# A change to a kernel

A Trainium2 kernel in raw Bass. Each change is traced through the code before it is run; then its result is given, and at the end why.

## The inputs

From the reference program:

~~~python
kernel_name = 'mk_lm_tower_d2_tok_ids256_r4_342f4c'
~~~

The reference program's inputs, by name, type and shape:

~~~text
x: int32 [32, 256]
L0_tok_W: float32 [50257, 64]
L0_attn_ln_g: float32 [64]
L0_attn_ln_b: float32 [64]
L0_attn_Wp: float32 [64, 64]
L0_attn_bp: float32 [64]
L0_attn_Wcf: float32 [64, 64]
L0_attn_bcf: float32 [64]
L0_attn_Wcb: float32 [64, 64]
L0_attn_bcb: float32 [64]
L0_attn_Wdbc_f: float32 [64, 48]
L0_attn_Wdt_f: float32 [16, 64]
L0_attn_bdt_f: float32 [64]
L0_attn_Alog_f: float32 [64, 16]
L0_attn_D_f: float32 [64]
L0_attn_Wdbc_b: float32 [64, 48]
L0_attn_Wdt_b: float32 [16, 64]
L0_attn_bdt_b: float32 [64]
L0_attn_Alog_b: float32 [64, 16]
L0_attn_D_b: float32 [64]
L0_ffn_router_w: float32 [8, 64]
L0_ffn_w1: float32 [8, 64, 64]
L0_ffn_b1: float32 [8, 64]
L0_ffn_w2: float32 [8, 64, 64]
L0_ffn_b2: float32 [8, 64]
L1_attn_ln_gamma: float32 [64]
L1_attn_ln_beta: float32 [64]
L1_attn_W_qkv: float32 [768, 64]
L1_attn_W_gate: float32 [256, 64]
L1_attn_b_gate: float32 [256]
L1_attn_W_final: float32 [64, 256]
L1_attn_b_final: float32 [64]
L1_ffn_weight: float32 [1, 8, 64, 64]
L1_ffn_proj_w: float32 [8, 64]
L1_ffn_proj_b: float32 [8]
L1_ffn_scale: float32 [1, 1, 64]
~~~

## The kernel

This version passes the check below. Parts that the changes do not touch are left out, as marked.

~~~python
from contextlib import ExitStack
import concourse.bass as bass
from concourse import mybir
F32 = mybir.dt.float32
BF16 = mybir.dt.bfloat16
I32 = mybir.dt.int32
U16 = mybir.dt.uint16
ALU = mybir.AluOpType
ACT = mybir.ActivationFunctionType
AX = mybir.AxisListType
P = 128
D = 64
SEQ = 256
BATCH = 32
GROUPS = 8
N = 512
TILES = 8
STATES = 16
DT_RANK = 16
EXPERTS = 8
HEADS = 8
HEAD_DIM = 32
EPS = 1e-5
STATE0, STATE_DT = 44, 2.5
ATT0, ATT_DT = 2, 1.7
ATT1 = ATT0 + ATT_DT * 34
BIN0, BIN_DT = ATT1 + 8, 0.7
PREP0 = 58
TAIL0 = 126
END = BIN0 + 15 + BIN_DT * (D + 2) + 1
SOFTPLUS_CAP = 40.0
RING = 3
RING_S = 4
_WIDTHS = [
# ... lines 35 to 45 left out
NCONST = _at
class Signal:
    def __init__(self, sem, per, seed=0):
        self.sem, self.per, self.seed = sem, per, seed
    def __call__(self, g, k):
        return self.sem, g * self.per + (k + self.seed)
def weave(*stages):
    at = [(next(s), i) for i, s in enumerate(stages)]
    while at:
        slot, i = min(at)
        at.remove((slot, i))
        following = next(stages[i], None)
        if following is not None:
            at.append((max(following, slot), i))
def iterations(fori, scan, experts, attention):
    weave(scan(0))
    weave(scan(1), experts(0))
    with fori(2, GROUPS) as i:
        weave(scan(i), experts(i - 1), attention(i - 2))
    weave(experts(GROUPS - 1), attention(GROUPS - 2))
    weave(attention(GROUPS - 1))
def not_first(g):
    return not isinstance(g, int) or g > 0
def bcast(ap, n):
    p, m = ap.shape
    return ap.unsqueeze(2).to_broadcast([p, m, n])
def build_tower(nc, table, ids, consts, selectors, ones_sel, w_exp, out):
    with ExitStack() as ctx:
        def sb(name, shape, dt=F32):
            return ctx.enter_context(nc.sbuf_tensor(name, shape, dt))
        signals = {}
        def sig(name, per, seed=0):
            s = Signal(ctx.enter_context(nc.semaphore(name)), per, seed)
            signals[name] = s
            return s
        cst = sb("cst", [P, NCONST])
        def C(name, i=0, w=None, rows=P):
            at, width = COL[name]
            w = width if w is None else w
            return cst[0:rows, at + i * w:at + (i + 1) * w]
# ... lines 86 to 89 left out
        idx_all = sb("idx_all", [P, (GROUPS + 1) * TILES], I32)
        idx = sb("idx", [P, TILES], I32)
        negA = sb("negA", [P, 2 * STATES])
        Wdt = sb("Wdt", [P, 2, P])
        half_bg = sb("half_bg", [P, 2])
        half_Wf = sb("half_Wf", [P, 2, D])
        emb = sb("emb", [P, N])
        hM = sb("hM", [P, N])
        hB = sb("hB", [P, N])
        stM = sb("stM", [P, 8, TILES])
        z1 = sb("z1", [P, N])
        um = sb("um", [P, 2, N])
        u = sb("u", [P, 2, N])
        r1 = um[0:96, :, :].rearrange("p j n -> p (j n)")
        SX = sb("SX", [96, 2, 2 * N], BF16)
# ... lines 105 to 108 left out
        hs = sb("hs", [P, 2, N])
        hi, mid = (bx[0:96, j, :].bitcast(BF16) for j in range(2))
        pC = sb("pC", [P, RING, N])
        xnF = pC[:, 0, :]
        xcM, sqM = pC[:, 1, :], pC[:, 2, :]
        xlM, xnM = sqM, xcM
        acc = sb("acc", [P, 2, N])
        th, sy, mF = pC, bx, hs[:, 0, :]
        hR = sb("hR", [P, N])
        xcR, sqR = sb("xcR", [P, N]), sb("sqR", [P, N])
        xR, xnR = sqR, xcR
        stR = sb("stR", [P, 8, TILES])
        aF = sb("aF", [P, N])
        nF = sb("nF", [P, N])
        rt = sb("rt", [P, 7, TILES * EXPERTS])
        rs8 = sb("rs8", [P, 9, TILES])
        comb = sb("comb", [P, TILES * EXPERTS])
        cT = nF[0:16, :]
# ... lines 127 to 138 left out
        nmx = sb("nmx", [P, RING_S, 2])
        rsum = sb("rsum", [P, RING_S, 2])
        rinv = sb("rinv", [P, RING_S, 2])
        prob = sb("prob", [P, RING_S, 2, SEQ])
        vs = sb("vs", [P, RING_S, 2, HEAD_DIM])
        xb = xcS[:, 0:N // 2].bitcast(BF16)
        G = xcS[0:96, N // 2:N].bitcast(BF16)
        sg = prob[:, :, 0, :].bitcast(BF16)
        outT = hS
        banks = [ctx.enter_context(nc.psum_tensor(f"ps{i}", [P, N], F32)) for i in range(8)]
        mb, eb, bb = ([b[:, :] for b in x] for x in (banks[0:2], banks[2:4], banks[4:8]))
        loaded = sig("loaded", 0)
        prepared = sig("prepared", 0)
        emb_landed = sig("emb_landed", 16 * TILES)
        idx_copied = sig("idx_copied", 1)
        emb_used = sig("emb_used", 1)
        chain_m, chain_e, chain_s = sig("chain_m", 3), sig("chain_e", 24), sig("chain_s", 2)
        ln_xc = [sig(f"ln_xc{i}", 1) for i in range(4)]
        ln_sq = [sig(f"ln_sq{i}", 1) for i in range(4)]
        ln_var = [sig(f"ln_var{i}", 1) for i in range(4)]
        ln_rs = [sig(f"ln_rs{i}", 6 if i in (0, 2) else 2) for i in range(4)]
        xl_ready = sig("xl_ready", 1)
        xn_ready = sig("xn_ready", 1)
        hM_ready = sig("hM_ready", 1)
        xnT_ready = sig("xnT_ready", 1)
        xnF_ready = sig("xnF_ready", 1)
        z1p_ready = sig("z1p_ready", 1)
        z1_ready = sig("z1_ready", 1)
        upre_ready = sig("upre_ready", 2)
# ... lines 168 to 192 left out
        h1_ready = sig("h1_ready", 1)
# ... lines 194 to 240 left out
        hR_done = sig("hR_done", 1)
        out_ready = sig("out_ready", 1)
        stored = sig("stored", 16, seed=16)
        LOADS = 5
        PREP_V = 3 + 3 + 8 * 6 + 1
        PREPARED = 1 + 1 + PREP_V
        block = ctx.enter_context(nc.Block())
        @block.sync
        def _(sp):
            sp.dma_start(idx_all[:, :], ids).then_inc(loaded.sem, 16)
            sp.dma_start(cst[:, :], consts).then_inc(loaded.sem, 16)
            sp.dma_start(sel[:, :, :].bitcast(U16), selectors).then_inc(loaded.sem, 16)
            sp.dma_start(ones_w[:, :, :].bitcast(U16), ones_sel).then_inc(loaded.sem, 16)
            sp.dma_start(kz[0:96, 0:8, :], w_exp).then_inc(loaded.sem, 16)
            sp.sem_inc(stored.sem, 16)
            def scan(g):
                yield 0
            def experts(g):
                yield 80
                for i in range(4):
                    sp.wait_ge(*pjA_done(g, 4 + i + 1))
                    if not_first(g):
                        sp.wait_ge(*sc_ready(g - 1, 32))
                    for r in range(4):
                        rows = slice(32 * r, 32 * r + 32)
                        sp.dma_start(kz[rows, 4 * i + r, :], kF[rows, i, :]).then_inc(kz_landed.sem, 16)
            def attention(g):
                yield END + 3
                sp.wait_ge(*out_ready(g, 1))
                start = g * P
                sp.dma_start(out[bass.ds(start, P), :], outT[:, :]).then_inc(stored.sem, 16)
            iterations(sp.Fori, scan, experts, attention)
            sp.wait_ge(*stored(GROUPS, 0))
            sp.wait_ge(*emb_landed(GROUPS + 1, 0))
        @block.gpsimd
        def _(pool):
            def gather(k):
                pool.indirect_dma_start(emb[:, k * D:(k + 1) * D], None, table,
                                        bass.IndirectOffsetOnAxis(ap=idx[:, k:k + 1], axis=0)
                                        ).then_inc(emb_landed.sem, 16)
            def root(g, i, st):
                var, rs, t, v2, r2 = (st[:, j, :] for j in range(1, 6))
                done = ln_rs[i]
                pool.wait_ge(*ln_var[i](g, 1))
                pool.tensor_tensor(t, var, C("eps64"), ALU.add).then_inc(done.sem, 1)
                pool.wait_ge(*done(g, 1))
                pool.tensor_tensor(rs, t, C("mhalf"), ALU.pow).then_inc(done.sem, 1)
                if done.per == 6:
                    pool.wait_ge(*done(g, 2))
                    pool.tensor_tensor(t, rs, rs, ALU.mult).then_inc(done.sem, 1)
                    pool.wait_ge(*done(g, 3))
                    pool.tensor_tensor(v2, t, var, ALU.mult).then_inc(done.sem, 1)
                    pool.wait_ge(*done(g, 4))
                    pool.tensor_tensor(v2, v2, C("eps"), ALU.add).then_inc(done.sem, 1)
                    pool.wait_ge(*done(g, 5))
                    pool.tensor_tensor(r2, v2, C("mhalf"), ALU.pow).then_inc(done.sem, 1)
            def normalise_again(g, i, xn, x, st):
                def tiles(ap):
                    return ap.rearrange("p (k d) -> p k d", k=TILES)
                pool.wait_ge(*ln_rs[i](g, 6))
                return pool.tensor_tensor(tiles(xn), tiles(x), bcast(st[:, 5, :], D), ALU.mult)
            pool.wait_ge(loaded.sem, 16 * LOADS)
            pool.tensor_copy(idx[:, :], idx_all[:, 0:TILES]).then_inc(idx_copied.sem, 1)
            pool.wait_ge(idx_copied.sem, 1)
            for k in range(TILES):
                gather(k)
            def scan(g):
                yield 0
                pool.wait_ge(*emb_landed(g, 16 * TILES))
                pool.wait_ge(*emb_used(g, 1))
                pool.tensor_copy(idx[:, :], idx_all[:, bass.ds(g * TILES + TILES, TILES)]).then_inc(idx_copied.sem, 1)
                yield 4.5
                pool.wait_ge(*idx_copied(g, 2))
                root(g, 0, stM)
                yield 8
                pool.wait_ge(*xl_ready(g, 1))
                normalise_again(g, 0, xnM, xlM, stM).then_inc(xn_ready.sem, 1)
                yield 10
                pool.tensor_tensor(hM[:, :], hM[:, :], xlM, ALU.add).then_inc(hM_ready.sem, 1)
                for k in range(TILES):
                    yield 14 + 3 * k
                    gather(k)
                yield STATE0 + 4
                pool.wait_ge(*delta_ready(g, 2))
                pool.tensor_tensor(du[:, 1, :], delta[:, 1, :], u[:, 1, :], ALU.mult).then_inc(du_b_ready.sem, 1)
                for d in range(2):
                    for n in range(STATES):
                        k = d * STATES + n
                        yield STATE0 + STATE_DT * k + 2.5
                        if n == 0:
                            pool.wait_ge(*acc_init(g, d + 1))
                        pool.wait_ge(*p_done(g, k + 1))
                        if n:
                            pool.wait_ge(*acc_done(g, k))
                        pool.tensor_tensor(acc[:, d, :], acc[:, d, :], pC[:, k % RING, :], ALU.add
                                           ).then_inc(acc_done.sem, 1)
            def experts(g):
                yield 4.5
                root(g, 1, stR)
                yield 10
                pool.wait_ge(*xm_ready(g, 1))
                pool.tensor_tensor(hR[:, :], hR[:, :], xR[:, :], ALU.add).then_inc(hm_ready.sem, 1)
                yield PREP0 + 4
                root(g, 2, stR)
                yield PREP0 + 8
                pool.wait_ge(*xa_ready(g, 1))
                normalise_again(g, 2, xnR[:, :], xR[:, :], stR).then_inc(xaa_ready.sem, 1)
                yield PREP0 + 9
                pool.tensor_tensor(hR[:, :], hR[:, :], xR[:, :], ALU.add).then_inc(hR_done.sem, 1)
            def attention(g):
                yield 0
                pool.wait_ge(*pjV_done(g, 4))
                for w in range(32):
                    sb_, a, r = w // 8, w // 4 % 2, w % 4
                    s, b = divmod(sb_, 2)
                    h = 4 * b + r
                    yield ATT0 + ATT_DT * w + 3.2
                    pool.wait_ge(*exp_done(g, 2 * w + 2))
                    if w >= RING_S:
                        pool.wait_ge(*ot_done(g, w - RING_S + 1))
                    pool.tensor_tensor(rinv[:, w % RING_S, :], rsum[:, w % RING_S, :], C("mone"), ALU.pow
                                       ).then_inc(rinv_ready.sem, 1)
                    pool.wait_ge(*rinv_ready(g, w + 1))
                    v = vT[:, 2 * s + a, :].rearrange("p (c m) -> p c m", c=2)[:, :, h * HEAD_DIM:(h + 1) * HEAD_DIM]
                    pool.tensor_tensor(vs[:, w % RING_S, :, :], v, bcast(rinv[:, w % RING_S, :], HEAD_DIM), ALU.mult
                                       ).then_inc(vs_ready.sem, 1)
                yield BIN0 + 4
                root(g, 3, stS)
            iterations(pool.Fori, scan, experts, attention)
        @block.tensor
        def _(pe):
            def flip(dst, src):
                for k in range(4):
                    i = pe.transpose(dst[:, k * P:(k + 1) * P], src[:, k * P:(k + 1) * P], ident)
                return i
            def mm(dst, lhsT, rhs, start=True, stop=True):
                return pe.matmul(dst, lhsT, rhs, start=start, stop=stop)
            def scan(g):
                yield 13.5
                pe.wait_ge(*xn_ready(g, 1))
                flip(mb[0], xnM).then_inc(xnT_ready.sem, 1)
                yield 16.5
                pe.wait_ge(*xnF_ready(g, 1))
                mm(mb[1], C("Wp"), xnF).then_inc(z1p_ready.sem, 1)
                for d in range(2):
                    yield 19 + d
                    if d == 0:
                        pe.wait_ge(*z1_ready(g, 1))
                    mm(mb[d], C("Wc", d, 128), z1[:, :]).then_inc(upre_ready.sem, 1)
                for d in range(2):
                    yield 27 + 5 * d
                    if d:
                        pe.wait_ge(*r1_ready(g, 1))
                    else:
                        pe.wait_ge(*u_ready(g, 2))
                    for j in range(2):
                        i = mm(mb[j][0:96, :], C("Wx", 2 * d + j, 96), u[:, d, :])
                    i.then_inc(xp_ready.sem, 1)
                for d in range(2):
                    yield 36.5 + d
                    pe.wait_ge(*r1_ready(g, 2))
                    mm(mb[d], Wdt[:, d, :], u[:, d, :]).then_inc(dpre_ready.sem, 1)
                for k in range(2 * STATES):
                    d, n = divmod(k, STATES)
                    yield STATE0 + STATE_DT * k - (1.7 if k else 1)
                    if k == 0:
                        pe.wait_ge(*delta_ready(g, 2))
                    else:
                        pe.wait_ge(*bx_done(g, k))
                    if n == 0:
                        pe.wait_ge(*sx_ready(g, d + 1))
                    mm(mb[0], sel[:, n, :], SX[:, d, 0:N]).then_inc(b_ready.sem, 1)
                    yield STATE0 + STATE_DT * k
                    if k:
                        pe.wait_ge(*p_done(g, k))
                    mm(mb[1], sel[:, n, :], SX[:, d, N:2 * N]).then_inc(c_ready.sem, 1)
                yield TAIL0 + 3
                pe.wait_ge(*m_ready(g, 1))
                flip(mb[0], mF).then_inc(mT_ready.sem, 1)
            def experts(g):
                def hidden(v):
                    if v == 1:
                        pe.wait_ge(*ls_ready(g, 1))
                    if v >= 2:
                        pe.wait_ge(*ge_ready(g, v - 1))
                    mm(eb[v % 2], C("W1", v, 128), aF[:, :]).then_inc(hp_ready.sem, 1)
                def spread(v):
                    ep, s = divmod(v, 2)
# ... lines 429 to 500 left out
            def attention(g):
# ... lines 502 to 543 left out
                pe.wait_ge(*xfF_ready(g, 2))
                mm(bb[1][0:96, :], C("proj"), aS[:, :]).then_inc(gp_ready.sem, 1)
                def expand(w):
                    if w >= 3:
                        pe.wait_ge(*sg_ready(g, w - 2))
                    o = 16 * (w % 4) + w // 4
                    mm(bb[w % 3], Wt[:, o, :], G).then_inc(w_ready.sem, 1)
                def reduce(w):
                    q, j = w % 4, w // 4
# ... lines 553 to 569 left out
            mm(mb[0][:, 0:P], C("dt_in", 0, 128, 32), C("dt_out", 0, 128, 32))
            mm(mb[1][:, 0:P], C("dt_in_b", 0, 128, 32), C("dt_out", 1, 128, 32)).then_inc(prepared.sem, 1)
            pe.wait_ge(prepared.sem, PREPARED)
            iterations(pe.Fori, scan, experts, attention)
        @block.scalar
        def _(act):
            def square(g, i, dst, src):
                act.wait_ge(*ln_xc[i](g, 1))
                act.activation(dst, src, ACT.Square).then_inc(ln_sq[i].sem, 1)
            def softplus_log(g, i):
                act.wait_ge(*um_ready(g, i + 1))
                act.activation(um[:, i % 2, :], um[:, i % 2, :], ACT.Exp).then_inc(se_ready.sem, 1)
                act.wait_ge(*se_ready(g, i + 1))
                act.activation(um[:, i % 2, :], um[:, i % 2, :], ACT.Ln, bias=1.0).then_inc(sl_ready.sem, 1)
            def scan(g):
                yield 0
                act.preload_act_table_set("natural_log_exp_and_others")
                yield 2.5
                square(g, 0, sqM, xcM)
                yield 15
                act.wait_ge(*xnT_ready(g, 1))
                act.activation(xnF, mb[0], ACT.Identity, bias=C("ln_b"), scale=C("ln_g")
                               ).then_inc(xnF_ready.sem, 1)
                yield 18
                act.wait_ge(*z1p_ready(g, 1))
                act.activation(z1[:, :], mb[1], ACT.Identity, bias=C("bp")).then_inc(z1_ready.sem, 1)
                for d in range(2):
                    yield 22.5 + 1.5 * d
                    softplus_log(g, d)
                for d in range(2):
                    yield 28.5 + 5 * d
                    act.wait_ge(*xp_ready(g, d + 1))
                    for j in range(2):
                        i = act.activation(hi[:, j * N:(j + 1) * N], mb[j][0:96, :], ACT.Copy)
                    i.then_inc(hi_ready.sem, 1)
                    yield 31.5 + 5 * d
                    act.wait_ge(*r1_ready(g, d + 1))
                    act.activation(mid, r1, ACT.Copy).then_inc(mid_ready.sem, 1)
                for d in range(2):
                    yield 39 + 1.5 * d
                    softplus_log(g, 2 + d)
                for k in range(2 * STATES):
                    d, n = divmod(k, STATES)
                    yield STATE0 + STATE_DT * k - 2
                    if n == 0:
                        act.wait_ge(*delta_ready(g, d + 1))
                    if n >= RING:
                        act.wait_ge(*h_done(g, k - RING + 1))
                    cols = slice(1, SEQ) if d == 0 else slice(0, SEQ - 1)
                    src = delta[:, d, :].rearrange("p (a t) -> p a t", a=2)[:, :, cols]
                    dst = dA[:, d, n % RING, :].rearrange("p (a t) -> p a t", a=2)[:, :, cols]
                    act.activation(dst, src, ACT.Exp, scale=negA[:, k:k + 1]).then_inc(dA_ready.sem, 1)
                yield TAIL0
                act.wait_ge(*acc_done(g, 2 * STATES))
                for d, src in enumerate((acc[:, 0, :], acc[:, 1, :], z1[:, :])):
                    act.activation(th[:, d, :], src, ACT.Tanh, scale=0.5).then_inc(th_ready.sem, 1)
            def experts(g):
                yield 2.5
                square(g, 1, sqR[:, :], xcR[:, :])
                yield 10.5
                act.wait_ge(*xmT_ready(g, 1))
                act.activation(aF[:, :], eb[0], ACT.Copy).then_inc(xmF_ready.sem, 1)
                def hidden():
                    for v in range(8):
# ... lines 634 to 645 left out
                act.wait_ge(*mo_mm(g, 8))
                act.activation(aF[:, :], eb[1], ACT.Copy).then_inc(moF_ready.sem, 1)
                yield PREP0 + 2
                square(g, 2, sqR[:, :], xcR[:, :])
                yield PREP0 + 9.5
                act.wait_ge(*xaT_ready(g, 1))
                act.activation(aF[:, :], eb[0], ACT.Copy).then_inc(xaF_ready.sem, 1)
                yield PREP0 + 14.5
                act.wait_ge(*xaT_ready(g, 2))
# ... lines 655 to 672 left out
            def attention(g):
                for w in range(32):
                    yield ATT0 + ATT_DT * w + 2
                    act.wait_ge(*nmx_ready(g, w + 1))
                    if w >= RING_S:
                        act.wait_ge(*ot_done(g, w - RING_S + 1))
                    for c in range(2):
                        act.activation(prob[:, w % RING_S, c, :], bb[w % 3][:, c * SEQ:(c + 1) * SEQ], ACT.Exp,
                                       bias=nmx[:, w % RING_S, c:c + 1], accum_out=rsum[:, w % RING_S, c:c + 1]
                                       ).then_inc(exp_done.sem, 1)
                yield ATT1 + 4
                act.wait_ge(*fo_ready(g, 1))
                act.activation(aS[:, :], bb[0], ACT.Identity, bias=C("bf")).then_inc(foF_ready.sem, 1)
                yield BIN0 + 2
                square(g, 3, sqS[:, :], xcS[:, :])
                yield BIN0 + 10.5
                act.wait_ge(*xfT_ready(g, 1))
                act.activation(aS[:, :], bb[0], ACT.Copy).then_inc(xfF_ready.sem, 1)
                act.activation(xb, bb[0], ACT.Sign).then_inc(xfF_ready.sem, 1)
                for w in range(D):
                    yield BIN0 + 15.5 + BIN_DT * w
                    act.wait_ge(*w_ready(g, w + 1))
                    if w >= RING_S:
                        act.wait_ge(*red_done(g, w - RING_S + 1))
                    act.activation(sg[:, w % RING_S, :], bb[w % 3], ACT.Sign).then_inc(sg_ready.sem, 1)
                yield END
                act.wait_ge(*red_done(g, D))
                act.activation(aS[:, :], bb[3], ACT.Identity, bias=0.0, scale=C("scale")).then_inc(yF_ready.sem, 1)
            act.wait_ge(loaded.sem, 16 * LOADS)
            act.activation(negA[:, :], C("Alog"), ACT.Exp).then_inc(prepared.sem, 1)
            act.wait_ge(prepared.sem, PREPARED)
            iterations(act.Fori, scan, experts, attention)
        @block.vector
        def _(dve):
            tt, ts, stt, red = dve.tensor_tensor, dve.tensor_scalar, dve.scalar_tensor_tensor, dve.tensor_reduce
            steps = {}
            def link(chain, g, ins):
                steps[chain] = steps.get(chain, 0) % chain.per + 1
                ins.then_inc(chain.sem, 1)
                dve.wait_ge(*chain(g, steps[chain]))
            def tiles(ap):
                return ap.rearrange("p (k d) -> p k d", k=TILES)
            def centre(chain, g, i, h, xc, st):
                link(chain, g, red(st[:, 0, :], tiles(h), AX.X, ALU.add))
                stt(tiles(xc), bcast(st[:, 0, :], D), -1.0 / D, tiles(h), ALU.mult, ALU.add).then_inc(ln_xc[i].sem, 1)
            def square_sum(g, i, sq, st):
                dve.wait_ge(*ln_sq[i](g, 1))
                red(st[:, 1, :], tiles(sq), AX.X, ALU.add).then_inc(ln_var[i].sem, 1)
            def normalise(g, i, x, xc, st):
                dve.wait_ge(*ln_rs[i](g, 2))
                return stt(tiles(x), tiles(xc), float(D) ** 0.5, bcast(st[:, 2, :], D), ALU.mult, ALU.mult)
            def clip(g, i, x, src, bias):
                ts(x, src, bias, None, ALU.add).then_inc(lin_ready.sem, 1)
                dve.wait_ge(*lin_ready(g, i + 1))
                ts(um[:, i % 2, :], x, SOFTPLUS_CAP, None, ALU.min).then_inc(um_ready.sem, 1)
            def softplus(g, i, x):
                dve.wait_ge(*sl_ready(g, i + 1))
                return tt(x, x, um[:, i % 2, :], ALU.max)
            def scan(g):
                def weigh_b(k):
                    d = k // STATES
                    dve.wait_ge(*b_ready(g, k + 1))
                    dve.wait_ge(*(du_b_ready if d else du_f_ready)(g, 1))
                    tt(bx[:, k % 2, :], du[:, d, :], mb[0], ALU.mult).then_inc(bx_done.sem, 1)
                yield 0
                dve.wait_ge(*emb_landed(g, 16 * TILES))
                if not_first(g):
                    dve.wait_ge(*h1_ready(g - 1, 1))
                tt(hM[:, :], emb[:, :], C("pe"), ALU.add).then_inc(emb_used.sem, 1)
                yield 1
                dve.wait_ge(*emb_used(g, 1))
                centre(chain_m, g, 0, hM[:, :], xcM, stM)
                yield 4
                square_sum(g, 0, sqM, stM)
                yield 7
                normalise(g, 0, xlM, xcM, stM).then_inc(xl_ready.sem, 1)
                for d in range(2):
                    yield 21 + 1.5 * d
                    dve.wait_ge(*upre_ready(g, d + 1))
                    clip(g, d, u[:, d, :], mb[d], C("bc", d, 1))
                for d in range(2):
                    yield 24.5 + 1.5 * d
                    softplus(g, d, u[:, d, :]).then_inc(u_ready.sem, 1)
                dve.wait_ge(*u_ready(g, 2))
                for d in range(2):
                    yield 30 + 5 * d
                    dve.wait_ge(*hi_ready(g, d + 1))
                    if d:
                        dve.wait_ge(*sx_ready(g, 1))
                    for j in range(2):
                        i = stt(r1[:, j * N:(j + 1) * N], hi[:, j * N:(j + 1) * N], C("n1", rows=96),
                                mb[j][0:96, :], ALU.mult, ALU.add)
                    i.then_inc(r1_ready.sem, 1)
                    yield 33 + 5 * d
                    dve.wait_ge(*r1_ready(g, d + 1))
                    dve.wait_ge(*mid_ready(g, d + 1))
                    stt(SX[:, d, :], mid, C("n2", rows=96), r1, ALU.mult, ALU.add).then_inc(sx_ready.sem, 1)
                for d in range(2):
                    yield 38 + d
                    if d == 0:
                        dve.wait_ge(*sx_ready(g, 2))
                    dve.wait_ge(*dpre_ready(g, d + 1))
                    clip(g, 2 + d, delta[:, d, :], mb[d], C("bdt", d, 1))
                yield 40.5
                for d in range(2):
                    ts(acc[:, d, :], u[:, d, :], C("Dskip", d, 1), None, ALU.mult).then_inc(acc_init.sem, 1)
                for d in range(2):
                    yield 41.5 + d
                    softplus(g, 2 + d, delta[:, d, :]).then_inc(delta_ready.sem, 1)
                dve.wait_ge(*delta_ready(g, 1))
                tt(du[:, 0, :], delta[:, 0, :], u[:, 0, :], ALU.mult).then_inc(du_f_ready.sem, 1)
                yield STATE0
                weigh_b(0)
                for k in range(2 * STATES):
# ... lines 787 to 795 left out
                    yield STATE0 + STATE_DT * k + 1.8
                    dve.wait_ge(*c_ready(g, k + 1))
                    dve.wait_ge(*h_done(g, k + 1))
                    if k == 2:
                        dve.wait_ge(*hM_ready(g, 1))
                    if k >= RING:
                        dve.wait_ge(*acc_done(g, k - RING + 1))
                    tt(pC[:, k % RING, :], hs[:, k % 2, :], mb[1], ALU.mult).then_inc(p_done.sem, 1)
                yield TAIL0 + 2
                dve.wait_ge(*acc_done(g, 2 * STATES))
                dve.wait_ge(*th_ready(g, 3))
                dve.wait_ge(*z1_ready(g, 1))
                stt(sy[:, 0, :], th[:, 0, :], 1.0, acc[:, 0, :], ALU.add, ALU.mult)
                link(chain_m, g, stt(sy[:, 1, :], th[:, 1, :], 1.0, acc[:, 1, :], ALU.add, ALU.mult))
                stt(th[:, 2, :], th[:, 2, :], 1.0, z1[:, :], ALU.add, ALU.mult)
                link(chain_m, g, tt(sy[:, 0, :], sy[:, 0, :], sy[:, 1, :], ALU.add))
                stt(mF, sy[:, 0, :], 0.25, th[:, 2, :], ALU.mult, ALU.mult).then_inc(m_ready.sem, 1)
                yield TAIL0 + 5
                dve.wait_ge(*mT_ready(g, 1))
                dve.wait_ge(*hM_ready(g, 1))
                tt(hB[:, :], hM[:, :], mb[0], ALU.add).then_inc(h1_ready.sem, 1)
            def experts(g):
                e8 = EXPERTS
                def t3(j):
                    return rt[:, j, :].rearrange("p (k e) -> p k e", e=e8)
                yield 0.2
                dve.wait_ge(*h1_ready(g, 1))
                if not_first(g):
                    dve.wait_ge(*hS_ready(g - 1, 1))
                link(chain_e, g, dve.tensor_copy(hR[:, :], hB[:, :]))
                yield 1
                centre(chain_e, g, 1, hR[:, :], xcR[:, :], stR)
                yield 4
                square_sum(g, 1, sqR[:, :], stR)
                yield 7.5
                normalise(g, 1, xR[:, :], xcR[:, :], stR).then_inc(xm_ready.sem, 1)
                mx, sm, ri, m1, i1, m2, i2, dn, rd = (rs8[:, j, :] for j in range(9))
                logits = eb[1][:, 0:TILES * e8].rearrange("p (k e) -> p k e", e=e8)
# ... lines 834 to 836 left out
                link(chain_e, g, red(mx, logits, AX.X, ALU.max))
                tt(t3(0), logits, bcast(mx, e8), ALU.subtract).then_inc(ls_ready.sem, 1)
                yield 16
                dve.wait_ge(*le_ready(g, 1))
# ... lines 841 to 887 left out
            def attention(g):
                def row_max(w):
                    dve.wait_ge(*sc_ready(g, w + 1))
                    red(nmx[:, w % RING_S, :], bb[w % 3].rearrange("p (c t) -> p c t", c=2), AX.X, ALU.max,
                        negate=True).then_inc(nmx_ready.sem, 1)
                yield 0
                dve.wait_ge(*hR_done(g, 1))
                if not_first(g):
                    dve.wait_ge(*stored(g, 0))
                dve.tensor_copy(hS[:, :], hR[:, :]).then_inc(hS_ready.sem, 1)
                for w in range(33):
                    if w < 32:
                        yield ATT0 + ATT_DT * w + 1.2
                        row_max(w)
                    if w >= 8 and w % 8 == 0:
                        i = w // 8 - 1
                        yield ATT0 + ATT_DT * (w - 1) + 4
                        dve.wait_ge(*ot_done(g, 8 * i + 8))
                        dve.wait_ge(*pjA_done(g, 8 + i + 1))
                        stt(og[:, i, :], thg[:, i, :], 1.0, bb[3], ALU.add, ALU.mult).then_inc(og_ready.sem, 1)
                yield BIN0
                dve.wait_ge(*foT_ready(g, 1))
                link(chain_s, g, tt(hS[:, :], hS[:, :], bb[1], ALU.add))
                centre(chain_s, g, 3, hS[:, :], xcS[:, :], stS)
                yield BIN0 + 3.5
                square_sum(g, 3, sqS[:, :], stS)
                yield BIN0 + 7.5
                normalise(g, 3, xS[:, :], xcS[:, :], stS).then_inc(xf_ready.sem, 1)
                yield BIN0 + 13.5
                dve.wait_ge(*gp_ready(g, 1))
                ts(G, bb[1][0:96, :], C("pb", rows=96), 0.0, ALU.add, ALU.is_gt).then_inc(G_ready.sem, 1)
                for w in range(D):
                    yield BIN0 + 16 + BIN_DT * w
                    if w == 0:
                        dve.wait_ge(*xfF_ready(g, 2))
                    dve.wait_ge(*sg_ready(g, w + 1))
                    tt(sg[:, w % RING_S, :], sg[:, w % RING_S, :], xb, ALU.mult).then_inc(zz_ready.sem, 1)
                yield END + 2
                dve.wait_ge(*yT_ready(g, 1))
                tt(outT[:, :], hS[:, :], bb[0], ALU.add).then_inc(out_ready.sem, 1)
            dve.wait_ge(loaded.sem, 16 * LOADS)
            dve.memset(dA[:, :, :, :], 0.0).then_inc(prepared.sem, 1)
            ts(half_bg[:, :], C("bg"), 0.5, None, ALU.mult).then_inc(prepared.sem, 1)
            ts(half_Wf[:, :, :].rearrange("p b d -> p (b d)"), C("Wf"), 0.5, None, ALU.mult).then_inc(prepared.sem, 1)
            dve.wait_ge(prepared.sem, 3 + 1 + 1)
            ts(negA[:, :], negA[:, :], -1.0, None, ALU.mult).then_inc(prepared.sem, 1)
            for d in range(2):
                dve.tensor_copy(Wdt[:, d, :], mb[d][:, 0:P]).then_inc(prepared.sem, 1)
            n = 3 + 1 + 1 + 3
            for q in range(8):
# ... lines 938 to 947 left out
                for s in range(2):
                    ts(Wt[:, 8 * q:8 * q + 8, s * D:(s + 1) * D], w.rearrange("p (o i) -> p o i", i=D),
                       C("w_s", s, 1, 96), None, ALU.mult).then_inc(prepared.sem, 1)
                n += 2
            dve.wait_ge(prepared.sem, n)
            dve.memset(kz[:, :, :], 0.0).then_inc(prepared.sem, 1)
            assert n + 1 == PREPARED, n
            iterations(dve.Fori, scan, experts, attention)
            assert all(steps[c] == c.per for c in steps), {k: v for k, v in zip("mes", steps.values())}
def layout(inputs):
    import numpy as np
    f = np.float32
    c = np.zeros((P, NCONST), f)
    def at(name, i=0, w=None):
        a, width = COL[name]
        w = width if w is None else w
        return c[:, a + i * w:a + (i + 1) * w]
# ... lines 965 to 1025 left out
    at("iota")[:] = np.tile(np.arange(EXPERTS, dtype=f), TILES)
# ... lines 1027 to 1051 left out
def kernel(**inputs):
# ... lines 1053 to 1057 left out
    args = [nc.dram_tensor(k, a.shape, mybir.dt.from_np(a.dtype), kind="ExternalInput").ap()
            for k, a in arrays.items()]
    args.append(nc.dram_tensor("out", (GROUPS * P, N), F32, kind="ExternalOutput").ap())
# ... lines 1061 to 1065 left out
~~~

## The check

Each version is built for the chip and then run in the instruction-level simulator with its race detector on. The run must end, and the outputs must be finite and agree with the reference within bounds. A version can fail by a data race, a semaphore race, a deadlock, NaN or inf, wrong values, a read of memory that it has not written, or a refusal by the build. The simulator fills memory that was never written with NaN and refuses most reads of bytes that still belong to an earlier tile.

## Change 1, to the kernel above

~~~diff
--- before.py
+++ after.py
@@ -1,4 +1,5 @@
 from contextlib import ExitStack
+from itertools import chain
 import concourse.bass as bass
 from concourse import mybir
 F32 = mybir.dt.float32
@@ -21,12 +22,13 @@
 HEADS = 8
 HEAD_DIM = 32
 EPS = 1e-5
-STATE0, STATE_DT = 44, 2.5
+STATE0, STATE_DT = 26, 2.5
 ATT0, ATT_DT = 2, 1.7
 ATT1 = ATT0 + ATT_DT * 34
 BIN0, BIN_DT = ATT1 + 8, 0.7
 PREP0 = 58
-TAIL0 = 126
+EMB0 = 98
+TAIL0 = 108
 END = BIN0 + 15 + BIN_DT * (D + 2) + 1
 SOFTPLUS_CAP = 40.0
 RING = 3
@@ -57,11 +59,12 @@
         following = next(stages[i], None)
         if following is not None:
             at.append((max(following, slot), i))
-def iterations(fori, scan, experts, attention):
-    weave(scan(0))
-    weave(scan(1), experts(0))
+def iterations(fori, embed, scan, experts, attention):
+    weave(embed(0))
+    weave(scan(0), embed(1))
+    weave(scan(1), chain(experts(0), embed(2)))
     with fori(2, GROUPS) as i:
-        weave(scan(i), experts(i - 1), attention(i - 2))
+        weave(scan(i), chain(experts(i - 1), embed(i + 1)), attention(i - 2))
     weave(experts(GROUPS - 1), attention(GROUPS - 2))
     weave(attention(GROUPS - 1))
 def not_first(g):
@@ -93,10 +96,10 @@
         Wdt = sb("Wdt", [P, 2, P])
         half_bg = sb("half_bg", [P, 2])
         half_Wf = sb("half_Wf", [P, 2, D])
-        emb = sb("emb", [P, N])
+        hN = sb("hN", [P, N])
+        z1N = sb("z1N", [P, N])
+        stM = sb("stM", [P, 8, TILES])
         hM = sb("hM", [P, N])
-        hB = sb("hB", [P, N])
-        stM = sb("stM", [P, 8, TILES])
         z1 = sb("z1", [P, N])
         um = sb("um", [P, 2, N])
         u = sb("u", [P, 2, N])
@@ -109,9 +112,6 @@
         hs = sb("hs", [P, 2, N])
         hi, mid = (bx[0:96, j, :].bitcast(BF16) for j in range(2))
         pC = sb("pC", [P, RING, N])
-        xnF = pC[:, 0, :]
-        xcM, sqM = pC[:, 1, :], pC[:, 2, :]
-        xlM, xnM = sqM, xcM
         acc = sb("acc", [P, 2, N])
         th, sy, mF = pC, bx, hs[:, 0, :]
         hR = sb("hR", [P, N])
@@ -120,6 +120,7 @@
         stR = sb("stR", [P, 8, TILES])
         aF = sb("aF", [P, N])
         nF = sb("nF", [P, N])
+        xcM, sqM, xlM, xnM, xnF = xcR[:, :], sqR[:, :], sqR[:, :], xcR[:, :], aF[:, :]
         rt = sb("rt", [P, 7, TILES * EXPERTS])
         rs8 = sb("rs8", [P, 9, TILES])
         comb = sb("comb", [P, TILES * EXPERTS])
@@ -139,6 +140,7 @@
         nmx = sb("nmx", [P, RING_S, 2])
         rsum = sb("rsum", [P, RING_S, 2])
         rinv = sb("rinv", [P, RING_S, 2])
+        spare = sb("spare", [P, TILES])
         prob = sb("prob", [P, RING_S, 2, SEQ])
         vs = sb("vs", [P, RING_S, 2, HEAD_DIM])
         xb = xcS[:, 0:N // 2].bitcast(BF16)
@@ -151,15 +153,20 @@
         prepared = sig("prepared", 0)
         emb_landed = sig("emb_landed", 16 * TILES)
         idx_copied = sig("idx_copied", 1)
-        emb_used = sig("emb_used", 1)
-        chain_m, chain_e, chain_s = sig("chain_m", 3), sig("chain_e", 24), sig("chain_s", 2)
+        pe_added = sig("pe_added", 1)
+        h_moved = sig("h_moved", 1)
+        z1_moved = sig("z1_moved", 1)
+        h1_moved = sig("h1_moved", 1)
+        chain_0, chain_m = sig("chain_0", 1), sig("chain_m", 2)
+        chain_e, chain_s = sig("chain_e", 23), sig("chain_s", 2)
         ln_xc = [sig(f"ln_xc{i}", 1) for i in range(4)]
         ln_sq = [sig(f"ln_sq{i}", 1) for i in range(4)]
         ln_var = [sig(f"ln_var{i}", 1) for i in range(4)]
         ln_rs = [sig(f"ln_rs{i}", 6 if i in (0, 2) else 2) for i in range(4)]
         xl_ready = sig("xl_ready", 1)
         xn_ready = sig("xn_ready", 1)
-        hM_ready = sig("hM_ready", 1)
+        hN_ready = sig("hN_ready", 1)
+        spare_done = sig("spare_done", 1)
         xnT_ready = sig("xnT_ready", 1)
         xnF_ready = sig("xnF_ready", 1)
         z1p_ready = sig("z1p_ready", 1)
@@ -253,6 +260,8 @@
             sp.dma_start(ones_w[:, :, :].bitcast(U16), ones_sel).then_inc(loaded.sem, 16)
             sp.dma_start(kz[0:96, 0:8, :], w_exp).then_inc(loaded.sem, 16)
             sp.sem_inc(stored.sem, 16)
+            def embed(g):
+                yield 0
             def scan(g):
                 yield 0
             def experts(g):
@@ -269,13 +278,13 @@
                 sp.wait_ge(*out_ready(g, 1))
                 start = g * P
                 sp.dma_start(out[bass.ds(start, P), :], outT[:, :]).then_inc(stored.sem, 16)
-            iterations(sp.Fori, scan, experts, attention)
+            iterations(sp.Fori, embed, scan, experts, attention)
             sp.wait_ge(*stored(GROUPS, 0))
             sp.wait_ge(*emb_landed(GROUPS + 1, 0))
         @block.gpsimd
         def _(pool):
             def gather(k):
-                pool.indirect_dma_start(emb[:, k * D:(k + 1) * D], None, table,
+                pool.indirect_dma_start(hN[:, k * D:(k + 1) * D], None, table,
                                         bass.IndirectOffsetOnAxis(ap=idx[:, k:k + 1], axis=0)
                                         ).then_inc(emb_landed.sem, 16)
             def root(g, i, st):
@@ -304,21 +313,23 @@
             pool.wait_ge(idx_copied.sem, 1)
             for k in range(TILES):
                 gather(k)
-            def scan(g):
-                yield 0
-                pool.wait_ge(*emb_landed(g, 16 * TILES))
-                pool.wait_ge(*emb_used(g, 1))
-                pool.tensor_copy(idx[:, :], idx_all[:, bass.ds(g * TILES + TILES, TILES)]).then_inc(idx_copied.sem, 1)
-                yield 4.5
-                pool.wait_ge(*idx_copied(g, 2))
+            def embed(g):
+                yield EMB0 + 4.5
                 root(g, 0, stM)
-                yield 8
+                yield EMB0 + 8
                 pool.wait_ge(*xl_ready(g, 1))
                 normalise_again(g, 0, xnM, xlM, stM).then_inc(xn_ready.sem, 1)
-                yield 10
-                pool.tensor_tensor(hM[:, :], hM[:, :], xlM, ALU.add).then_inc(hM_ready.sem, 1)
+                yield EMB0 + 10
+                pool.tensor_tensor(hN[:, :], hN[:, :], xlM, ALU.add).then_inc(hN_ready.sem, 1)
+            def scan(g):
+                yield 0.5
+                pool.wait_ge(*emb_landed(g, 16 * TILES))
+                pool.tensor_copy(idx[:, :], idx_all[:, bass.ds(g * TILES + TILES, TILES)]).then_inc(idx_copied.sem, 1)
+                pool.wait_ge(*idx_copied(g, 2))
+                pool.wait_ge(*h_moved(g, 1))
+                pool.tensor_tensor(spare[:, :], C("eps"), C("eps"), ALU.mult).then_inc(spare_done.sem, 1)
                 for k in range(TILES):
-                    yield 14 + 3 * k
+                    yield 3 + 4 * k
                     gather(k)
                 yield STATE0 + 4
                 pool.wait_ge(*delta_ready(g, 2))
@@ -366,7 +377,7 @@
                                        ).then_inc(vs_ready.sem, 1)
                 yield BIN0 + 4
                 root(g, 3, stS)
-            iterations(pool.Fori, scan, experts, attention)
+            iterations(pool.Fori, embed, scan, experts, attention)
         @block.tensor
         def _(pe):
             def flip(dst, src):
@@ -375,20 +386,23 @@
                 return i
             def mm(dst, lhsT, rhs, start=True, stop=True):
                 return pe.matmul(dst, lhsT, rhs, start=start, stop=stop)
+            def embed(g):
+                yield EMB0 + 13.5
+                pe.wait_ge(*xn_ready(g, 1))
+                flip(eb[0], xnM).then_inc(xnT_ready.sem, 1)
+                yield EMB0 + 16.5
+                pe.wait_ge(*xnF_ready(g, 1))
+                mm(eb[1], C("Wp"), xnF).then_inc(z1p_ready.sem, 1)
             def scan(g):
-                yield 13.5
-                pe.wait_ge(*xn_ready(g, 1))
-                flip(mb[0], xnM).then_inc(xnT_ready.sem, 1)
-                yield 16.5
-                pe.wait_ge(*xnF_ready(g, 1))
-                mm(mb[1], C("Wp"), xnF).then_inc(z1p_ready.sem, 1)
-                for d in range(2):
-                    yield 19 + d
+                for d in range(2):
+                    yield 1 + d
                     if d == 0:
                         pe.wait_ge(*z1_ready(g, 1))
-                    mm(mb[d], C("Wc", d, 128), z1[:, :]).then_inc(upre_ready.sem, 1)
-                for d in range(2):
-                    yield 27 + 5 * d
+                        if not_first(g):
+                            pe.wait_ge(*h1_ready(g - 1, 1))
+                    mm(mb[d], C("Wc", d, 128), z1N[:, :]).then_inc(upre_ready.sem, 1)
+                for d in range(2):
+                    yield 9 + 5 * d
                     if d:
                         pe.wait_ge(*r1_ready(g, 1))
                     else:
@@ -397,7 +411,7 @@
                         i = mm(mb[j][0:96, :], C("Wx", 2 * d + j, 96), u[:, d, :])
                     i.then_inc(xp_ready.sem, 1)
                 for d in range(2):
-                    yield 36.5 + d
+                    yield 18.5 + d
                     pe.wait_ge(*r1_ready(g, 2))
                     mm(mb[d], Wdt[:, d, :], u[:, d, :]).then_inc(dpre_ready.sem, 1)
                 for k in range(2 * STATES):
@@ -570,7 +584,7 @@
             mm(mb[0][:, 0:P], C("dt_in", 0, 128, 32), C("dt_out", 0, 128, 32))
             mm(mb[1][:, 0:P], C("dt_in_b", 0, 128, 32), C("dt_out", 1, 128, 32)).then_inc(prepared.sem, 1)
             pe.wait_ge(prepared.sem, PREPARED)
-            iterations(pe.Fori, scan, experts, attention)
+            iterations(pe.Fori, embed, scan, experts, attention)
         @block.scalar
         def _(act):
             def square(g, i, dst, src):
@@ -581,32 +595,37 @@
                 act.activation(um[:, i % 2, :], um[:, i % 2, :], ACT.Exp).then_inc(se_ready.sem, 1)
                 act.wait_ge(*se_ready(g, i + 1))
                 act.activation(um[:, i % 2, :], um[:, i % 2, :], ACT.Ln, bias=1.0).then_inc(sl_ready.sem, 1)
+            def embed(g):
+                yield EMB0 + 2.5
+                if not isinstance(g, int) or g > 1:
+                    act.wait_ge(*hR_done(g - 2, 1))
+                square(g, 0, sqM, xcM)
+                yield EMB0 + 15
+                act.wait_ge(*xnT_ready(g, 1))
+                act.activation(xnF, eb[0], ACT.Identity, bias=C("ln_b"), scale=C("ln_g")
+                               ).then_inc(xnF_ready.sem, 1)
+                yield EMB0 + 18
+                act.wait_ge(*z1p_ready(g, 1))
+                if not_first(g):
+                    act.wait_ge(*z1_moved(g - 1, 1))
+                act.activation(z1N[:, :], eb[1], ACT.Identity, bias=C("bp")).then_inc(z1_ready.sem, 1)
             def scan(g):
                 yield 0
                 act.preload_act_table_set("natural_log_exp_and_others")
-                yield 2.5
-                square(g, 0, sqM, xcM)
-                yield 15
-                act.wait_ge(*xnT_ready(g, 1))
-                act.activation(xnF, mb[0], ACT.Identity, bias=C("ln_b"), scale=C("ln_g")
-                               ).then_inc(xnF_ready.sem, 1)
-                yield 18
-                act.wait_ge(*z1p_ready(g, 1))
-                act.activation(z1[:, :], mb[1], ACT.Identity, bias=C("bp")).then_inc(z1_ready.sem, 1)
-                for d in range(2):
-                    yield 22.5 + 1.5 * d
+                for d in range(2):
+                    yield 4.5 + 1.5 * d
                     softplus_log(g, d)
                 for d in range(2):
-                    yield 28.5 + 5 * d
+                    yield 10.5 + 5 * d
                     act.wait_ge(*xp_ready(g, d + 1))
                     for j in range(2):
                         i = act.activation(hi[:, j * N:(j + 1) * N], mb[j][0:96, :], ACT.Copy)
                     i.then_inc(hi_ready.sem, 1)
-                    yield 31.5 + 5 * d
+                    yield 13.5 + 5 * d
                     act.wait_ge(*r1_ready(g, d + 1))
                     act.activation(mid, r1, ACT.Copy).then_inc(mid_ready.sem, 1)
                 for d in range(2):
-                    yield 39 + 1.5 * d
+                    yield 21 + 1.5 * d
                     softplus_log(g, 2 + d)
                 for k in range(2 * STATES):
                     d, n = divmod(k, STATES)
@@ -701,7 +720,7 @@
             act.wait_ge(loaded.sem, 16 * LOADS)
             act.activation(negA[:, :], C("Alog"), ACT.Exp).then_inc(prepared.sem, 1)
             act.wait_ge(prepared.sem, PREPARED)
-            iterations(act.Fori, scan, experts, attention)
+            iterations(act.Fori, embed, scan, experts, attention)
         @block.vector
         def _(dve):
             tt, ts, stt, red = dve.tensor_tensor, dve.tensor_scalar, dve.scalar_tensor_tensor, dve.tensor_reduce
@@ -728,34 +747,40 @@
             def softplus(g, i, x):
                 dve.wait_ge(*sl_ready(g, i + 1))
                 return tt(x, x, um[:, i % 2, :], ALU.max)
+            def embed(g):
+                yield EMB0
+                dve.wait_ge(*emb_landed(g, 16 * TILES))
+                tt(hN[:, :], hN[:, :], C("pe"), ALU.add).then_inc(pe_added.sem, 1)
+                yield EMB0 + 1
+                dve.wait_ge(*pe_added(g, 1))
+                centre(chain_0, g, 0, hN[:, :], xcM, stM)
+                yield EMB0 + 4
+                square_sum(g, 0, sqM, stM)
+                yield EMB0 + 7
+                normalise(g, 0, xlM, xcM, stM).then_inc(xl_ready.sem, 1)
             def scan(g):
                 def weigh_b(k):
                     d = k // STATES
                     dve.wait_ge(*b_ready(g, k + 1))
                     dve.wait_ge(*(du_b_ready if d else du_f_ready)(g, 1))
                     tt(bx[:, k % 2, :], du[:, d, :], mb[0], ALU.mult).then_inc(bx_done.sem, 1)
-                yield 0
-                dve.wait_ge(*emb_landed(g, 16 * TILES))
+                yield 0.5
+                dve.wait_ge(*hN_ready(g, 1))
                 if not_first(g):
-                    dve.wait_ge(*h1_ready(g - 1, 1))
-                tt(hM[:, :], emb[:, :], C("pe"), ALU.add).then_inc(emb_used.sem, 1)
-                yield 1
-                dve.wait_ge(*emb_used(g, 1))
-                centre(chain_m, g, 0, hM[:, :], xcM, stM)
-                yield 4
-                square_sum(g, 0, sqM, stM)
-                yield 7
-                normalise(g, 0, xlM, xcM, stM).then_inc(xl_ready.sem, 1)
-                for d in range(2):
-                    yield 21 + 1.5 * d
+                    dve.wait_ge(*h1_moved(g - 1, 1))
+                dve.tensor_copy(hM[:, :], hN[:, :]).then_inc(h_moved.sem, 1)
+                dve.wait_ge(*z1_ready(g, 1))
+                dve.tensor_copy(z1[:, :], z1N[:, :]).then_inc(z1_moved.sem, 1)
+                for d in range(2):
+                    yield 3 + 1.5 * d
                     dve.wait_ge(*upre_ready(g, d + 1))
                     clip(g, d, u[:, d, :], mb[d], C("bc", d, 1))
                 for d in range(2):
-                    yield 24.5 + 1.5 * d
+                    yield 6.5 + 1.5 * d
                     softplus(g, d, u[:, d, :]).then_inc(u_ready.sem, 1)
                 dve.wait_ge(*u_ready(g, 2))
                 for d in range(2):
-                    yield 30 + 5 * d
+                    yield 12 + 5 * d
                     dve.wait_ge(*hi_ready(g, d + 1))
                     if d:
                         dve.wait_ge(*sx_ready(g, 1))
@@ -763,21 +788,21 @@
                         i = stt(r1[:, j * N:(j + 1) * N], hi[:, j * N:(j + 1) * N], C("n1", rows=96),
                                 mb[j][0:96, :], ALU.mult, ALU.add)
                     i.then_inc(r1_ready.sem, 1)
-                    yield 33 + 5 * d
+                    yield 15 + 5 * d
                     dve.wait_ge(*r1_ready(g, d + 1))
                     dve.wait_ge(*mid_ready(g, d + 1))
                     stt(SX[:, d, :], mid, C("n2", rows=96), r1, ALU.mult, ALU.add).then_inc(sx_ready.sem, 1)
                 for d in range(2):
-                    yield 38 + d
+                    yield 20 + d
                     if d == 0:
                         dve.wait_ge(*sx_ready(g, 2))
                     dve.wait_ge(*dpre_ready(g, d + 1))
                     clip(g, 2 + d, delta[:, d, :], mb[d], C("bdt", d, 1))
-                yield 40.5
+                yield 22.5
                 for d in range(2):
                     ts(acc[:, d, :], u[:, d, :], C("Dskip", d, 1), None, ALU.mult).then_inc(acc_init.sem, 1)
                 for d in range(2):
-                    yield 41.5 + d
+                    yield 23.5 + d
                     softplus(g, 2 + d, delta[:, d, :]).then_inc(delta_ready.sem, 1)
                 dve.wait_ge(*delta_ready(g, 1))
                 tt(du[:, 0, :], delta[:, 0, :], u[:, 0, :], ALU.mult).then_inc(du_f_ready.sem, 1)
@@ -796,15 +821,13 @@
                     yield STATE0 + STATE_DT * k + 1.8
                     dve.wait_ge(*c_ready(g, k + 1))
                     dve.wait_ge(*h_done(g, k + 1))
-                    if k == 2:
-                        dve.wait_ge(*hM_ready(g, 1))
                     if k >= RING:
                         dve.wait_ge(*acc_done(g, k - RING + 1))
                     tt(pC[:, k % RING, :], hs[:, k % 2, :], mb[1], ALU.mult).then_inc(p_done.sem, 1)
                 yield TAIL0 + 2
                 dve.wait_ge(*acc_done(g, 2 * STATES))
                 dve.wait_ge(*th_ready(g, 3))
-                dve.wait_ge(*z1_ready(g, 1))
+                dve.wait_ge(*z1_moved(g, 1))
                 stt(sy[:, 0, :], th[:, 0, :], 1.0, acc[:, 0, :], ALU.add, ALU.mult)
                 link(chain_m, g, stt(sy[:, 1, :], th[:, 1, :], 1.0, acc[:, 1, :], ALU.add, ALU.mult))
                 stt(th[:, 2, :], th[:, 2, :], 1.0, z1[:, :], ALU.add, ALU.mult)
@@ -812,8 +835,8 @@
                 stt(mF, sy[:, 0, :], 0.25, th[:, 2, :], ALU.mult, ALU.mult).then_inc(m_ready.sem, 1)
                 yield TAIL0 + 5
                 dve.wait_ge(*mT_ready(g, 1))
-                dve.wait_ge(*hM_ready(g, 1))
-                tt(hB[:, :], hM[:, :], mb[0], ALU.add).then_inc(h1_ready.sem, 1)
+                dve.wait_ge(*h_moved(g, 1))
+                tt(hM[:, :], hM[:, :], mb[0], ALU.add).then_inc(h1_ready.sem, 1)
             def experts(g):
                 e8 = EXPERTS
                 def t3(j):
@@ -822,8 +845,9 @@
                 dve.wait_ge(*h1_ready(g, 1))
                 if not_first(g):
                     dve.wait_ge(*hS_ready(g - 1, 1))
-                link(chain_e, g, dve.tensor_copy(hR[:, :], hB[:, :]))
+                dve.tensor_copy(hR[:, :], hM[:, :]).then_inc(h1_moved.sem, 1)
                 yield 1
+                dve.wait_ge(*h1_moved(g, 1))
                 centre(chain_e, g, 1, hR[:, :], xcR[:, :], stR)
                 yield 4
                 square_sum(g, 1, sqR[:, :], stR)
@@ -952,7 +976,7 @@
             dve.wait_ge(prepared.sem, n)
             dve.memset(kz[:, :, :], 0.0).then_inc(prepared.sem, 1)
             assert n + 1 == PREPARED, n
-            iterations(dve.Fori, scan, experts, attention)
+            iterations(dve.Fori, embed, scan, experts, attention)
             assert all(steps[c] == c.per for c in steps), {k: v for k, v in zip("mes", steps.values())}
 def layout(inputs):
     import numpy as np
~~~

### Trace

1. Hunks in order.
- `chain` is imported. STATE0 goes 44→26 and TAIL0 126→108; EMB0=98 is new.
- `iterations` gains `embed`: embed(0) alone, embed(1) with scan(0), embed(2) after experts(0), and embed(i+1) after experts(i-1) in the loop.
- `emb` and `hB` go; `hN`, `z1N` and `spare` come. `xcM/xnM`, `sqM/xlM` and `xnF` move from `pC` to `xcR`, `sqR` and `aF`.
- Semaphores: `pe_added`, `h_moved`, `z1_moved`, `h1_moved`, `chain_0`, `hN_ready`, `spare_done` are new; `emb_used` and `hM_ready` go; chain_m is 2, chain_e 23.
- Pool: gathers write hN; the root and normalise for LN 0 move to embed; a spare op is added.
- PE: embed uses eb[0] and eb[1]; the Wc matmuls read z1N and wait for h1_ready(g-1).
- ACT: embed does square, xnF and z1N, with waits on hR_done(g-2) and z1_moved(g-1).
- DVE: embed is split off; scan copies hN→hM and z1N→z1; the tail writes hM in place; experts copies hM→hR.

2. Trips. `fori(2, GROUPS)` gives i=2..7, so embed runs for 0,1,2 and then 3..8. embed(8) exists, with no scan(8) after it. Its data: scan(7) gathers from idx_all columns 64..71, inside the 72 columns. DVE waits emb_landed(8,128)=1152, and nine groups of 128 give 1152. The final SP wait is also 1152. No hang there.

3. Do the chain counts fit? chain_0 links once per embed (per=1). chain_m links twice in the tail (per=2). chain_e loses the hR copy link, 24→23. The assertion holds, and `zip("mes", ...)` is only a message. The name `chain` inside `link` is a parameter, so it does not disturb the module import.

4. Gathers against hN. Pool in scan(g) waits emb_landed(g), copies idx, waits idx_copied(g,2)=g+2 (one initial increment plus g+1), then h_moved(g)=g+1, which DVE gives after reading hN. Before that copy DVE waited hN_ready(g). All earlier hN accesses are thereby ordered. The spare op writes 8 columns from `C("eps")`, a width already used by root; its operands are SBUF, legal for Pool.

5. hM in place. DVE experts(g) at slot 0.2 copies hM to hR and increments h1_moved; scan(g+1) at 0.5 waits `h1_moved(g - 1, 1)` in its own numbering. For scan(1) this is value 1, from experts(0). At i=4 it is 4, from experts(3). The wait follows its producer in DVE order, so there is no cycle.

6. z1N. PE reads it in scan(g); ACT rewrites it in embed(g+1). ACT has passed um_ready for that scan, which DVE gave after upre_ready, and also waits z1_moved(g). Ordered. The z1 copy by DVE follows th_ready of the previous scan; the Tanh on ACT waits acc_done(32), which follows p_done, later than the copy on DVE.

7. mb banks. The new first PE write needs z1_ready(g) and h1_ready(g-1); DVE issues h1_ready last, after its reads of mb[0] and mb[1]. No collision there.

8. Is there a wait cycle near the tail? DVE embed 98, 99, 102, 105; ACT square 100.5; Pool root 102.5, normalise 106, add 108; PE 111.5, 114.5; ACT 113, 116. State k=31: p at 105.3, Pool add at 106, ACT tanh 108, DVE 110, PE 111, DVE 113. Each producer has the lower slot. Pool's gathers end at 31, pushing du_b and add 0 to 31; p3, at 35.3, is the first p needing acc_done(1). No cycle in the printed lines.

9. Aliases at the start of embed(g), where experts(g-2) used xcR, sqR and aF. ACT waits hR_done(g-2) before `square` overwrites sqR. aF is written after xnT_ready, from a PE flip queued after the experts matmuls; the Trainium skill's TensorE page says matmuls complete in program order. Whether DVE has seen the xnR flip before centre writes xcR rests on the left-out DVE experts lines, and is not settled here.

10. Aliases after embed in a middle trip, i=4. embed(4) ran in trip 3. In trip 4 DVE does experts(3) slot 0.2 (the copy), then scan(4) slot 0.5: waits hN_ready(4)=5 and z1_ready(4)=5, then experts slot 1 centre into xcR and ln_xc[1]. ACT's square(3,1) into sqR waits that ln_xc. Thus Pool's `pool.tensor_tensor(hN[:, :], hN[:, :], xlM, ALU.add)`, which reads sqR, is ordered before the ACT write, through DVE's hN_ready wait, which belongs to scan.

11. What replaces that in the epilogue `weave(experts(GROUPS - 1), attention(GROUPS - 2))`? There is no scan(8). DVE: attention(6) waits hR_done(6)=7 (Pool slot 67 of trip 7) and stored(6); experts(7) waits h1_ready(7) and hS_ready(6), copies, and does centre to xcR.
 - For xcR: DVE's END+2 step of attention(5) in trip 7 waited yT_ready, whose flip is left out. If it sits around END on PE, it follows the embed(8) flip at 111.5, so xcR and Pool's normalise are covered.
 - For sqR: the Pool add of embed(8), slot 108, comes after xn_ready. Its only increment is hN_ready→9. The Pool block is wholly printed: no other access or increment is issued on Pool between slot 108 of the last trip and root(7,1) at 4.5 of the epilogue.

12. Could any wait order that add before ACT's square(7,1)? ACT at epilogue slot 2.5 waits only `ln_xc[1](7,1)`. DVE gives that after centre, with no wait on a Pool increment later than xn_ready(8). hN_ready's printed waiter is `dve.wait_ge(*hN_ready(g, 1))` in scan, last executed with g=7, value 8. The left-out lines cannot help through another Pool semaphore, because Pool makes no other increment in that interval, and the name is new while those lines are unchanged. The loops are per-engine `Fori`; no printed barrier stands at their end.

13. So Pool reads sqR[:, 0:512] as xlM for embed(8) while ACT may write sqR[:, 0:512] as the square for group 7. The useless result in hN harms no output, so values would stay right; the access pair is still unordered. The architecture page says engines are independent and synchronise only through semaphores.

14. Other places: spare and the five extra semaphores are small; the SBUF total cannot be formed. embed(8) on ACT waits hR_done(6) and z1_moved(7)=8, both given in trip 7.

15. Weighing: counts, slots and steady-state trips hold together. The drain is where the moved alias loses its guard: embed(8) on Pool against experts(7) on ACT over sqR, on every schedule without an ordering edge. Residual doubt is whether the detector reports a pair far apart in time. The forecast is a data race on sqR after the loop.

Verdict before the run: it fails with a data race (chance of passing: 22 in 100).

### Result

The version failed with a data race.

~~~text
RaceCondition: Single-core race (core 0)
WRITE(sqR) without proper synchronization with prior op READ(sqR) which is Pool instruction #903, but this WRITE is only synchronized with Pool instructions through #902.
Prior Instruction I-1112 :  PL TensorTensor out=[dt.float32@hN_set:[[512, 128], [1, 512]]] in=[dt.float32@hN_set:[[512, 128], [1, 512]], dt.float32@sqR_set:[[512, 128], [1, 512]]] op=AluOpType.add  update:S[hN_ready]++1
Current Instruction I-5307 : ACT Activation wait:S[ln_xc1]>=8 out=[dt.float32@sqR_set:[[512, 128], [1, 512]]] in=[dt.float32@xcR_set:[[512, 128], [1, 512]], 0, 1, 0] func=ActivationFunctionType.Square  update:S[ln_sq1]++1
~~~

## Trying a fix

Step 12 found this fault: Pool #903, whose increment is hN_ready, is embed(8)'s add reading sqR; ACT I-5307 is square(7, 1), waiting ln_xc1>=8. A DVE wait for hN_ready(g + 1, 1) before centre supplies the missing edge, carried to ACT by ln_xc1.

~~~diff
--- before.py
+++ after.py
@@ -849,4 +849,5 @@
                 yield 1
                 dve.wait_ge(*h1_moved(g, 1))
+                dve.wait_ge(*hN_ready(g + 1, 1))
                 centre(chain_e, g, 1, hR[:, :], xcR[:, :], stR)
                 yield 4
~~~

For g=7 the wait is for 9, which embed(8) gives in the last trip, before the epilogue on Pool, so no cycle arises. For g=0 to 6, scan(g + 1) on DVE has already waited for the same count. No space or chain count changes. The remaining risk is a second epilogue race among left-out experts or attention lines that the first message hid; the steady trips were already passed, so that weighs little. Chance of passing: 88 in 100.

The patched version passed the check.

The pass confirms that one `hN_ready` wait on DVE, carried to ACT by `ln_xc1`, closes the reported pair; the patched version was not run on a chip. For the check this cures the fault. It orders a little more in the drain than the reported pair needs: `centre` writes `xcR`, not `sqR`, yet it and the later DVE work now wait for Pool's add. The code shows no further place to mend.

## Why change 1 failed

The rule that decides the case is that engines run independently and order their accesses only through semaphores; it comes from the Trainium skill's architecture page. Before the change `xlM` was `pC[:, 2, :]`, and DVE's wait for `hM_ready` at `k == 2` held back the next write of it.

By the code, a late add could spoil only group 8's `hN`, which nothing uses, so a chip's output would not be harmed (not run).

On a chip. Only the checker objects to this; by the code and the pages no harm to the result on a chip follows (not run).

The trace in hindsight. The forecast of a data race on `sqR` after the loop was right. Steps 11 and 12 decided it, and both hold.

Step 9 and the `xcR` part of step 11 rested on left-out lines. The checker finds no race there in the patched version, whose added wait also orders Pool's use of `xcR` before `centre` in the drain, though not directly the flip on PE. The same pass settles the counts of step 3, the slot order of step 8 and the space doubt of step 14. Step 15's doubt about a pair far apart in time is settled by the message: the detector reports it.

To carry over. When a software-pipelined stage is hoisted one group ahead and its scratch is aliased to another stage's buffers, find which stage's wait guards each alias, then check the drain, where the extra trip of the hoisted stage has no consumer to perform that wait.
